# Rework of the raw-semaphore pairwise-interaction kernel: 128-row tiles, four two-row input buffers loaded from the scalar queue, four large output chunks, unrolled engine programs and a primed PSUM hand-off

A Trainium2 kernel in raw Bass, reviewed for correctness before it was run.

## The reference

~~~python
import numpy as np
import jax
import jax.numpy as jnp
def _softmax(x, axis=-1):
    return jax.nn.softmax(x, axis=axis)
def _gelu(x):
    return jax.nn.gelu(x, approximate=True)
def _silu(x):
    return jax.nn.silu(x)
def _sigmoid(x):
    return jax.nn.sigmoid(x)
def _layernorm(x, axis=-1, eps=1e-05):
    m = jnp.mean(x, axis=axis, keepdims=True)
    v = jnp.var(x, axis=axis, keepdims=True)
    return (x - m) / jnp.sqrt(v + eps)
def _scatter_add(tgt, idx, src, axis=0):
    return tgt.at[idx].add(src)
def _segment_sum(src, seg, n):
    return jax.ops.segment_sum(src, seg, n)
kernel_name = 'mk_rec_standalone_d1_rec_r8_e301df'
def setup_inputs(seed: int=0):
    np.random.seed(seed)
    _w = jnp.asarray
    def _rec_inputs():
        import jax
        import jax.numpy as jnp
        _rk = jax.random.key(seed)
        r_x = -0.000392918 + 0.999932 * jax.random.normal(jax.random.fold_in(_rk, 1), (2048, 32, 64), jnp.float32)
        return r_x
    r_x = _rec_inputs()
    def _L0_rec_setup():
        import jax, jax.numpy as jnp
        import numpy as np
        B, F, E = (1024, 32, 64)
        key = jax.random.key(seed)
        k1, k2 = jax.random.split(key)
        x = jax.random.normal(k1, (B, F, E), dtype=jnp.float32)
        W = jax.random.normal(k2, (E, E), dtype=jnp.float32) * (1.0 / np.sqrt(E))
        return {'x': x, 'W': W}
    _L0_rec_all = _L0_rec_setup()
    _L0_rec_in = {k: v for k, v in _L0_rec_all.items() if k in ('W',)}
    del _L0_rec_all
    return {'r_x': r_x, 'L0_rec_W': _L0_rec_in['W']}
def reference(r_x, L0_rec_W):
    import jax
    import jax.numpy as jnp
    def _L0_rec_ref(x, W):
        import jax, jax.numpy as jnp
        import numpy as np
        B, F, E = (1024, 32, 64)
        f = x.shape[1]
        i_idx, j_idx = jnp.triu_indices(f, k=1)
        xw = jnp.einsum('bfe,ed->bfd', x, W)
        return xw[:, i_idx, :] * x[:, j_idx, :]
    y = _L0_rec_ref(r_x, L0_rec_W)
    return y
_drawn_inputs = setup_inputs
def setup_inputs(seed=0):
    import zlib
    import numpy as np
    out = dict(_drawn_inputs(seed))
    spreads = {}
    factors = {}
    for name, (base, spread) in spreads.items():
        noise = np.random.default_rng([zlib.crc32(name.encode()), seed]).standard_normal(out[name].shape)
        drawn = base * np.exp(spread * noise) if base else spread * noise
        out[name] = jnp.asarray(drawn.astype(out[name].dtype))
    for name, factor in factors.items():
        out[name] = (out[name] * factor).astype(out[name].dtype)
    return out
~~~

## The kernel before

This version passed the check below.

~~~python
from contextlib import ExitStack
import concourse.bass as bass
from concourse import mybir
ALU = mybir.AluOpType
F32 = mybir.dt.float32
LANES = 128
ROWS = 2
GROUP = 2
SLOTS = 8
CUTS = (0, 8, 16, 32)
def pair_pieces(F, chunk_pairs):
    chunks = [[] for _ in range(F * (F - 1) // 2 // chunk_pairs)]
    at = 0
    for i in range(F - 1):
        j = i + 1
        while j < F:
            place = at % chunk_pairs
            n = min(F - j, chunk_pairs - place)
            chunks[at // chunk_pairs].append((i, j, n, place))
            at += n
            j += n
    return chunks
def pairwise_interaction_kernel(nc: bass.Bass, x: bass.AP, W: bass.AP, out: bass.AP):
    B, F, E = x.shape
    PAIRS = F * (F - 1) // 2
    TILES = B // (LANES * ROWS)
    GROUPS = F // GROUP
    CHUNK = F - 1
    CHUNKS = PAIRS // CHUNK
    LAPS = CHUNKS // SLOTS
    PARTS = len(CUTS) - 1
    EARLY = CUTS[-2] - 1
    chunks = pair_pieces(F, CHUNK)
    assert B % (LANES * ROWS * 2) == 0 and PAIRS % CHUNK == 0 and CHUNKS % SLOTS == 0
    BANK = 512
    assert 2 * E == LANES and ROWS * GROUP * E <= BANK and F % GROUP == 0 and TILES >= 4
    assert CUTS[0] == 0 and CUTS[-1] == F and all(cut % GROUP == 0 for cut in CUTS)
    x_tiles = x.rearrange("(t r p) f e -> t p r f e", p=LANES, r=ROWS)
    out_tiles = out.rearrange("(t r p) q e -> t p r (q e)", p=LANES, r=ROWS)
    with ExitStack() as ctx:
        def sb(name, shape):
            return ctx.enter_context(nc.sbuf_tensor(name, shape, F32))
        def psum(name, shape):
            return ctx.enter_context(nc.psum_tensor(name, shape, F32))
        def sem(name):
            return ctx.enter_context(nc.semaphore(name))
        x_sb = [sb(f"x_sb{n}", [LANES, ROWS, F, E]) for n in range(2)]
        xw_sb = [sb(f"xw_sb{n}", [LANES, ROWS, F, E]) for n in range(2)]
        out_ring = [sb(f"out_ring{n}", [LANES, ROWS, CHUNK * E]) for n in range(SLOTS)]
        W_sb = sb("W_sb", [LANES, E])
        identity = sb("identity", [LANES, LANES])
        xT_sb = [sb(f"xT_sb{n}", [LANES, ROWS, GROUP // 2, LANES]) for n in range(2)]
        xT_ps = [psum(f"xT_ps{n}", [LANES, ROWS, GROUP // 2, LANES]) for n in range(2)]
        xw_bank = [[psum(f"xw_bank{n}_{odd}", [LANES, BANK]) for odd in range(2)] for n in range(2)]
        xw_ps = [[bank[:, 0:ROWS * GROUP // 2 * E].rearrange("p (r m e) -> p r m e", r=ROWS, e=E) for bank in banks]
                 for banks in xw_bank]
        W_landed = sem("W_landed")
        identity_zeroed = sem("identity_zeroed")
        identity_ready = sem("identity_ready")
        x_landed = [[sem(f"x_landed{n}_{part}") for part in range(PARTS)] for n in range(2)]
        transposed = sem("transposed")
        xT_copied = sem("xT_copied")
        projected = sem("projected")
        xw_copied = sem("xw_copied")
        chunk_ready = sem("chunk_ready")
        early_ready = sem("early_ready")
        early_stored = sem("early_stored")
        stored = [sem(f"stored{n}") for n in range(SLOTS)]
        block = ctx.enter_context(nc.Block())
        @block.gpsimd
        def _(pool):
            nc.gpsimd.memset(identity[:], 0.0).then_inc(identity_zeroed, 1)
            pool.wait_ge(identity_zeroed, 1)
            nc.gpsimd.affine_select(out=identity[:], in_=identity[:], compare_op=ALU.not_equal, fill=1.0,
                                    base=0, pattern=[[-1, LANES]], channel_multiplier=1).then_inc(identity_ready, 1)
        @block.sync
        def _(sp):
            def load_x(t, buf):
                for part in range(PARTS):
                    f0, f1 = CUTS[part:part + 2]
                    sp.dma_start(x_sb[buf][:, :, f0:f1, :],
                                 x_tiles[t, :, :, f0:f1, :]).then_inc(x_landed[buf][part], 16)
            def store_chunk(t, c, skip=0):
                sp.wait_ge(chunk_ready, t * CHUNKS + c + 1)
                sp.dma_start(out_tiles[t, :, :, (c * CHUNK + skip) * E:(c + 1) * CHUNK * E],
                             out_ring[c % SLOTS][:, :, skip * E:]).then_inc(stored[c % SLOTS], 16)
            def store_then_load(k, buf, first=False):
                t = 2 * k + buf
                for c in range(CHUNKS):
                    store_chunk(t, c, skip=EARLY if first and c == 0 else 0)
                load_x(t + 2, buf)
            load_x(0, 0)
            load_x(1, 1)
            sp.wait_ge(early_ready, 1)
            sp.dma_start(out_tiles[0, :, :, 0:EARLY * E],
                         out_ring[0][:, :, 0:EARLY * E]).then_inc(early_stored, 16)
            for buf in range(2):
                store_then_load(0, buf, first=buf == 0)
            with sp.Fori(1, TILES // 2 - 1) as k:
                for buf in range(2):
                    store_then_load(k, buf)
            for t in range(TILES - 2, TILES):
                for c in range(CHUNKS):
                    store_chunk(t, c)
            sp.wait_ge(early_stored, 16)
            for slot in range(SLOTS):
                sp.wait_ge(stored[slot], 16 * TILES * LAPS)
        @block.tensor
        def _(pe):
            def tile(k, buf, first):
                t = 2 * k + buf
                def transpose_group(g):
                    if g * GROUP in CUTS:
                        pe.wait_ge(x_landed[buf][CUTS.index(g * GROUP)], 16 * (k + 1))
                    for r in range(ROWS):
                        for m in range(GROUP // 2):
                            f = g * GROUP + 2 * m
                            two = x_sb[buf][:, r, f:f + 2, :].rearrange("p f e -> p (f e)")
                            last = nc.tensor.transpose(xT_ps[g % 2][:, r, m, :], two, identity[:])
                    last.then_inc(transposed, 1)
                def project_group(g):
                    pe.wait_ge(xT_copied, t * GROUPS + g + 1)
                    if not (first and g < 2):
                        pe.wait_ge(xw_copied, 2 * (t * GROUPS + max(g - 1, 0)))
                    for r in range(ROWS):
                        for m in range(GROUP // 2):
                            for odd in range(2):
                                rows = slice(odd * E, (odd + 1) * E)
                                last = nc.tensor.matmul(xw_ps[g % 2][odd][:, r, m, :],
                                                        xT_sb[g % 2][rows, r, m, :], W_sb[rows, :],
                                                        start=True, stop=True)
                    last.then_inc(projected, 1)
                transpose_group(0)
                for g in range(GROUPS):
                    if g + 1 < GROUPS:
                        transpose_group(g + 1)
                    if first and g == 0:
                        pe.wait_ge(W_landed, 32)
                    project_group(g)
            pe.wait_ge(identity_ready, 1)
            for buf in range(2):
                tile(0, buf, first=buf == 0)
            with pe.Fori(1, TILES // 2) as k:
                for buf in range(2):
                    tile(k, buf, first=False)
        @block.scalar
        def _(act):
            def tile(k, buf, first):
                t = 2 * k + buf
                def copy_xT(g):
                    act.wait_ge(transposed, t * GROUPS + g + 1)
                    nc.scalar.copy(xT_sb[g % 2][:], xT_ps[g % 2][:]).then_inc(xT_copied, 1)
                def copy_xw(g):
                    act.wait_ge(projected, t * GROUPS + g + 1)
                    for odd in range(2):
                        nc.scalar.copy(xw_sb[buf][:, :, g * GROUP + odd:(g + 1) * GROUP:2, :],
                                       xw_ps[g % 2][odd]).then_inc(xw_copied, 1)
                copy_xT(0)
                for g in range(GROUPS):
                    if g + 1 < GROUPS:
                        copy_xT(g + 1)
                    copy_xw(g)
                if not first:
                    act.wait_ge(chunk_ready, t * CHUNKS)
            for odd in range(2):
                act.dma_start(W_sb[odd * E:(odd + 1) * E, :], W).then_inc(W_landed, 16)
            for buf in range(2):
                tile(0, buf, first=buf == 0)
            with act.Fori(1, TILES // 2) as k:
                for buf in range(2):
                    tile(k, buf, first=False)
        @block.vector
        def _(dve):
            def tile(k, buf, first):
                t = 2 * k + buf
                def multiply(slot, i, j, n, place):
                    return nc.vector.tensor_tensor(
                        slot[:, :, place:place + n, :],
                        xw_sb[buf][:, :, i:i + 1, :].to_broadcast([LANES, ROWS, n, E]),
                        x_sb[buf][:, :, j:j + n, :], ALU.mult)
                for c in range(CHUNKS):
                    if not (first and c < SLOTS):
                        dve.wait_ge(stored[c % SLOTS], 16 * (t * LAPS + c // SLOTS))
                    if first and c == SLOTS:
                        dve.wait_ge(early_stored, 16)
                    slot = out_ring[c % SLOTS][:].rearrange("p r (q e) -> p r q e", e=E)
                    for i, j, n, place in chunks[c]:
                        if i % GROUP == 0 and j == i + 1:
                            dve.wait_ge(xw_copied, 2 * (t * GROUPS + i // GROUP + 1))
                        if i == 0:
                            for part in range(PARTS):
                                dve.wait_ge(x_landed[buf][part], 16 * (k + 1))
                                if first or part == PARTS - 1:
                                    n = CUTS[part + 1] - j
                                    last = multiply(slot, i, j, n, place)
                                    j, place = j + n, place + n
                                    if first and part == PARTS - 2:
                                        last.then_inc(early_ready, 1)
                        else:
                            last = multiply(slot, i, j, n, place)
                    last.then_inc(chunk_ready, 1)
            for buf in range(2):
                tile(0, buf, first=buf == 0)
            with dve.Fori(1, TILES // 2) as k:
                for buf in range(2):
                    tile(k, buf, first=False)
def kernel(r_x, L0_rec_W):
    import numpy as _np
    import concourse.bacc as _bacc
    from concourse import mybir as _mybir
    from concourse.bass_utils import run_bass_kernel_spmd as _run
    nc = _bacc.Bacc("TRN2", target_bir_lowering=False, num_devices=1)
    arrays, args = {}, []
    for name, a in (("x", r_x), ("W", L0_rec_W)):
        a = _np.ascontiguousarray(a)
        arrays[f"in_{name}_dram"] = a
        args.append(nc.dram_tensor(f"in_{name}_dram", a.shape, _mybir.dt.from_np(a.dtype), kind="ExternalInput").ap())
    batch, features, width = arrays["in_x_dram"].shape
    out = nc.dram_tensor("out_dram", (batch, features * (features - 1) // 2, width), _mybir.dt.float32,
                         kind="ExternalOutput").ap()
    pairwise_interaction_kernel(nc, *args, out)
    r = _run(nc, [arrays], core_ids=[0])
    return r.results[0]["out_dram"]
~~~

## The change

The kernel multiplies every projected feature row xW[i] by every later feature row x[j]. This version works on sixteen tiles of 128 batch rows. It loads two consecutive batch rows per partition into one of four x buffers from the ACT queue, and stores each tile as four chunks of 124 pairs from the SP queue. SP, ACT and DVE are fully unrolled, while PE keeps one two-trip loop over eight tiles. An initial credit on `xw_copied` lets every PE trip use the same wait formula, with no special first tile.

~~~diff
--- before.py
+++ after.py
@@ -4,11 +4,12 @@
 ALU = mybir.AluOpType
 F32 = mybir.dt.float32
 LANES = 128
 ROWS = 2
-GROUP = 2
-SLOTS = 8
-CUTS = (0, 8, 16, 32)
+XBUFS = 4
+GROUP = 4
+CHUNKS = 4
+XW_PRIME = 4
 def pair_pieces(F, chunk_pairs):
     chunks = [[] for _ in range(F * (F - 1) // 2 // chunk_pairs)]
     at = 0
     for i in range(F - 1):
@@ -22,51 +23,45 @@
     return chunks
 def pairwise_interaction_kernel(nc: bass.Bass, x: bass.AP, W: bass.AP, out: bass.AP):
     B, F, E = x.shape
     PAIRS = F * (F - 1) // 2
-    TILES = B // (LANES * ROWS)
+    TILES = B // LANES
+    LOADS = TILES // ROWS
     GROUPS = F // GROUP
-    CHUNK = F - 1
-    CHUNKS = PAIRS // CHUNK
-    LAPS = CHUNKS // SLOTS
-    PARTS = len(CUTS) - 1
-    EARLY = CUTS[-2] - 1
+    HALF = GROUP // 2
+    CHUNK = PAIRS // CHUNKS
+    LAP = XBUFS * ROWS
     chunks = pair_pieces(F, CHUNK)
-    assert B % (LANES * ROWS * 2) == 0 and PAIRS % CHUNK == 0 and CHUNKS % SLOTS == 0
-    BANK = 512
-    assert 2 * E == LANES and ROWS * GROUP * E <= BANK and F % GROUP == 0 and TILES >= 4
-    assert CUTS[0] == 0 and CUTS[-1] == F and all(cut % GROUP == 0 for cut in CUTS)
-    x_tiles = x.rearrange("(t r p) f e -> t p r f e", p=LANES, r=ROWS)
-    out_tiles = out.rearrange("(t r p) q e -> t p r (q e)", p=LANES, r=ROWS)
+    assert B % (LANES * ROWS) == 0 and PAIRS % CHUNKS == 0 and TILES % LAP == 0
+    assert 2 * E == LANES and F % GROUP == 0 and GROUP % 2 == 0 and GROUPS % 2 == 0
+    x_loads = x.rearrange("(g p r) f e -> g p r f e", p=LANES, r=ROWS)
+    out_tiles = out.rearrange("(g p r) q e -> g r p (q e)", p=LANES, r=ROWS)
     with ExitStack() as ctx:
         def sb(name, shape):
             return ctx.enter_context(nc.sbuf_tensor(name, shape, F32))
         def psum(name, shape):
             return ctx.enter_context(nc.psum_tensor(name, shape, F32))
         def sem(name):
             return ctx.enter_context(nc.semaphore(name))
-        x_sb = [sb(f"x_sb{n}", [LANES, ROWS, F, E]) for n in range(2)]
-        xw_sb = [sb(f"xw_sb{n}", [LANES, ROWS, F, E]) for n in range(2)]
-        out_ring = [sb(f"out_ring{n}", [LANES, ROWS, CHUNK * E]) for n in range(SLOTS)]
+        x_sb = [sb(f"x_sb{n}", [LANES, ROWS, F, E]) for n in range(XBUFS)]
+        xw_sb = [sb(f"xw_sb{n}", [LANES, F, E]) for n in range(2)]
+        out_ring = [sb(f"out_ring{n}", [LANES, CHUNK * E]) for n in range(CHUNKS)]
         W_sb = sb("W_sb", [LANES, E])
         identity = sb("identity", [LANES, LANES])
-        xT_sb = [sb(f"xT_sb{n}", [LANES, ROWS, GROUP // 2, LANES]) for n in range(2)]
-        xT_ps = [psum(f"xT_ps{n}", [LANES, ROWS, GROUP // 2, LANES]) for n in range(2)]
-        xw_bank = [[psum(f"xw_bank{n}_{odd}", [LANES, BANK]) for odd in range(2)] for n in range(2)]
-        xw_ps = [[bank[:, 0:ROWS * GROUP // 2 * E].rearrange("p (r m e) -> p r m e", r=ROWS, e=E) for bank in banks]
-                 for banks in xw_bank]
+        xT_sb = [sb(f"xT_sb{n}", [LANES, HALF, LANES]) for n in range(2)]
+        xT_ps = [psum(f"xT_ps{n}", [LANES, HALF, LANES]) for n in range(2)]
+        xw_bank = [[psum(f"xw_bank{n}_{odd}", [LANES, 512]) for odd in range(2)] for n in range(2)]
+        xw_ps = [[bank[:, 0:HALF * E].rearrange("p (m e) -> p m e", e=E) for bank in banks] for banks in xw_bank]
         W_landed = sem("W_landed")
         identity_zeroed = sem("identity_zeroed")
         identity_ready = sem("identity_ready")
-        x_landed = [[sem(f"x_landed{n}_{part}") for part in range(PARTS)] for n in range(2)]
+        x_landed = [[sem(f"x_landed{n}_{r}") for r in range(ROWS if n == 0 else 1)] for n in range(XBUFS)]
         transposed = sem("transposed")
         xT_copied = sem("xT_copied")
         projected = sem("projected")
         xw_copied = sem("xw_copied")
         chunk_ready = sem("chunk_ready")
-        early_ready = sem("early_ready")
-        early_stored = sem("early_stored")
-        stored = [sem(f"stored{n}") for n in range(SLOTS)]
+        stored = [sem(f"stored{n}") for n in range(CHUNKS)]
         block = ctx.enter_context(nc.Block())
         @block.gpsimd
         def _(pool):
             nc.gpsimd.memset(identity[:], 0.0).then_inc(identity_zeroed, 1)
@@ -74,137 +69,97 @@
             nc.gpsimd.affine_select(out=identity[:], in_=identity[:], compare_op=ALU.not_equal, fill=1.0,
                                     base=0, pattern=[[-1, LANES]], channel_multiplier=1).then_inc(identity_ready, 1)
         @block.sync
         def _(sp):
-            def load_x(t, buf):
-                for part in range(PARTS):
-                    f0, f1 = CUTS[part:part + 2]
-                    sp.dma_start(x_sb[buf][:, :, f0:f1, :],
-                                 x_tiles[t, :, :, f0:f1, :]).then_inc(x_landed[buf][part], 16)
-            def store_chunk(t, c, skip=0):
-                sp.wait_ge(chunk_ready, t * CHUNKS + c + 1)
-                sp.dma_start(out_tiles[t, :, :, (c * CHUNK + skip) * E:(c + 1) * CHUNK * E],
-                             out_ring[c % SLOTS][:, :, skip * E:]).then_inc(stored[c % SLOTS], 16)
-            def store_then_load(k, buf, first=False):
-                t = 2 * k + buf
+            for t in range(TILES):
+                g, r = divmod(t, ROWS)
                 for c in range(CHUNKS):
-                    store_chunk(t, c, skip=EARLY if first and c == 0 else 0)
-                load_x(t + 2, buf)
-            load_x(0, 0)
-            load_x(1, 1)
-            sp.wait_ge(early_ready, 1)
-            sp.dma_start(out_tiles[0, :, :, 0:EARLY * E],
-                         out_ring[0][:, :, 0:EARLY * E]).then_inc(early_stored, 16)
-            for buf in range(2):
-                store_then_load(0, buf, first=buf == 0)
-            with sp.Fori(1, TILES // 2 - 1) as k:
-                for buf in range(2):
-                    store_then_load(k, buf)
-            for t in range(TILES - 2, TILES):
-                for c in range(CHUNKS):
-                    store_chunk(t, c)
-            sp.wait_ge(early_stored, 16)
-            for slot in range(SLOTS):
-                sp.wait_ge(stored[slot], 16 * TILES * LAPS)
+                    sp.wait_ge(chunk_ready, t * CHUNKS + c + 1)
+                    sp.dma_start(out_tiles[g, r, :, c * CHUNK * E:(c + 1) * CHUNK * E],
+                                 out_ring[c][:]).then_inc(stored[c], 16)
+            for slot in range(CHUNKS):
+                sp.wait_ge(stored[slot], 16 * TILES)
         @block.tensor
         def _(pe):
-            def tile(k, buf, first):
-                t = 2 * k + buf
-                def transpose_group(g):
-                    if g * GROUP in CUTS:
-                        pe.wait_ge(x_landed[buf][CUTS.index(g * GROUP)], 16 * (k + 1))
+            def transpose_group(buf, r, g):
+                for m in range(HALF):
+                    f = g * GROUP + 2 * m
+                    two = x_sb[buf][:, r, f:f + 2, :].rearrange("p f e -> p (f e)")
+                    last = nc.tensor.transpose(xT_ps[g % 2][:, m, :], two, identity[:])
+                last.then_inc(transposed, 1)
+            def project_group(t, g):
+                pe.wait_ge(xT_copied, t * GROUPS + g + 1)
+                pe.wait_ge(xw_copied, XW_PRIME + 2 * (t * GROUPS + g - 1))
+                for m in range(HALF):
+                    for odd in range(2):
+                        rows = slice(odd * E, (odd + 1) * E)
+                        last = nc.tensor.matmul(xw_ps[g % 2][odd][:, m, :], xT_sb[g % 2][rows, m, :], W_sb[rows, :],
+                                                start=True, stop=True)
+                last.then_inc(projected, 1)
+            pe.wait_ge(identity_ready, 1)
+            pe.wait_ge(W_landed, 32)
+            with pe.Fori(0, TILES // LAP) as k:
+                for buf in range(XBUFS):
                     for r in range(ROWS):
-                        for m in range(GROUP // 2):
-                            f = g * GROUP + 2 * m
-                            two = x_sb[buf][:, r, f:f + 2, :].rearrange("p f e -> p (f e)")
-                            last = nc.tensor.transpose(xT_ps[g % 2][:, r, m, :], two, identity[:])
-                    last.then_inc(transposed, 1)
-                def project_group(g):
-                    pe.wait_ge(xT_copied, t * GROUPS + g + 1)
-                    if not (first and g < 2):
-                        pe.wait_ge(xw_copied, 2 * (t * GROUPS + max(g - 1, 0)))
+                        t = k * LAP + (buf * ROWS + r)
+                        if r < len(x_landed[buf]):
+                            pe.wait_ge(x_landed[buf][r], 16 * (k + 1))
+                        transpose_group(buf, r, 0)
+                        for g in range(GROUPS):
+                            if g + 1 < GROUPS:
+                                transpose_group(buf, r, g + 1)
+                            project_group(t, g)
+        @block.scalar
+        def _(act):
+            def load(g):
+                buf = g % XBUFS
+                if buf == 0:
                     for r in range(ROWS):
-                        for m in range(GROUP // 2):
-                            for odd in range(2):
-                                rows = slice(odd * E, (odd + 1) * E)
-                                last = nc.tensor.matmul(xw_ps[g % 2][odd][:, r, m, :],
-                                                        xT_sb[g % 2][rows, r, m, :], W_sb[rows, :],
-                                                        start=True, stop=True)
-                    last.then_inc(projected, 1)
-                transpose_group(0)
+                        act.dma_start(x_sb[0][:, r], x_loads[g, :, r]).then_inc(x_landed[0][r], 16)
+                else:
+                    act.dma_start(x_sb[buf][:], x_loads[g]).then_inc(x_landed[buf][0], 16)
+            def copy_xT(t, g):
+                act.wait_ge(transposed, t * GROUPS + g + 1)
+                nc.scalar.copy(xT_sb[g % 2][:], xT_ps[g % 2][:]).then_inc(xT_copied, 1)
+            def copy_xw(t, g):
+                act.wait_ge(projected, t * GROUPS + g + 1)
+                for odd in range(2):
+                    nc.scalar.copy(xw_sb[t % 2][:, g * GROUP + odd:(g + 1) * GROUP:2, :],
+                                   xw_ps[g % 2][odd]).then_inc(xw_copied, 1)
+            for odd in range(2):
+                act.dma_start(W_sb[odd * E:(odd + 1) * E, :], W).then_inc(W_landed, 16)
+            for g in range(XBUFS):
+                load(g)
+            act.sem_inc(xw_copied, XW_PRIME)
+            for t in range(TILES):
+                copy_xT(t, 0)
+                if t >= 2:
+                    act.wait_ge(chunk_ready, (t - 1) * CHUNKS)
+                    done, r = divmod(t - 2, ROWS)
+                    if r == ROWS - 1 and done + XBUFS < LOADS:
+                        load(done + XBUFS)
                 for g in range(GROUPS):
                     if g + 1 < GROUPS:
-                        transpose_group(g + 1)
-                    if first and g == 0:
-                        pe.wait_ge(W_landed, 32)
-                    project_group(g)
-            pe.wait_ge(identity_ready, 1)
-            for buf in range(2):
-                tile(0, buf, first=buf == 0)
-            with pe.Fori(1, TILES // 2) as k:
-                for buf in range(2):
-                    tile(k, buf, first=False)
-        @block.scalar
-        def _(act):
-            def tile(k, buf, first):
-                t = 2 * k + buf
-                def copy_xT(g):
-                    act.wait_ge(transposed, t * GROUPS + g + 1)
-                    nc.scalar.copy(xT_sb[g % 2][:], xT_ps[g % 2][:]).then_inc(xT_copied, 1)
-                def copy_xw(g):
-                    act.wait_ge(projected, t * GROUPS + g + 1)
-                    for odd in range(2):
-                        nc.scalar.copy(xw_sb[buf][:, :, g * GROUP + odd:(g + 1) * GROUP:2, :],
-                                       xw_ps[g % 2][odd]).then_inc(xw_copied, 1)
-                copy_xT(0)
-                for g in range(GROUPS):
-                    if g + 1 < GROUPS:
-                        copy_xT(g + 1)
-                    copy_xw(g)
-                if not first:
-                    act.wait_ge(chunk_ready, t * CHUNKS)
-            for odd in range(2):
-                act.dma_start(W_sb[odd * E:(odd + 1) * E, :], W).then_inc(W_landed, 16)
-            for buf in range(2):
-                tile(0, buf, first=buf == 0)
-            with act.Fori(1, TILES // 2) as k:
-                for buf in range(2):
-                    tile(k, buf, first=False)
+                        copy_xT(t, g + 1)
+                    copy_xw(t, g)
         @block.vector
         def _(dve):
-            def tile(k, buf, first):
-                t = 2 * k + buf
-                def multiply(slot, i, j, n, place):
-                    return nc.vector.tensor_tensor(
-                        slot[:, :, place:place + n, :],
-                        xw_sb[buf][:, :, i:i + 1, :].to_broadcast([LANES, ROWS, n, E]),
-                        x_sb[buf][:, :, j:j + n, :], ALU.mult)
+            for t in range(TILES):
+                load, r = divmod(t, ROWS)
+                buf = load % XBUFS
                 for c in range(CHUNKS):
-                    if not (first and c < SLOTS):
-                        dve.wait_ge(stored[c % SLOTS], 16 * (t * LAPS + c // SLOTS))
-                    if first and c == SLOTS:
-                        dve.wait_ge(early_stored, 16)
-                    slot = out_ring[c % SLOTS][:].rearrange("p r (q e) -> p r q e", e=E)
+                    if t > 0:
+                        dve.wait_ge(stored[c], 16 * t)
+                    slot = out_ring[c][:].rearrange("p (q e) -> p q e", e=E)
                     for i, j, n, place in chunks[c]:
+                        if i == 0 and r < len(x_landed[buf]):
+                            dve.wait_ge(x_landed[buf][r], 16 * (load // XBUFS + 1))
                         if i % GROUP == 0 and j == i + 1:
-                            dve.wait_ge(xw_copied, 2 * (t * GROUPS + i // GROUP + 1))
-                        if i == 0:
-                            for part in range(PARTS):
-                                dve.wait_ge(x_landed[buf][part], 16 * (k + 1))
-                                if first or part == PARTS - 1:
-                                    n = CUTS[part + 1] - j
-                                    last = multiply(slot, i, j, n, place)
-                                    j, place = j + n, place + n
-                                    if first and part == PARTS - 2:
-                                        last.then_inc(early_ready, 1)
-                        else:
-                            last = multiply(slot, i, j, n, place)
+                            dve.wait_ge(xw_copied, XW_PRIME + 2 * (t * GROUPS + i // GROUP + 1))
+                        last = nc.vector.tensor_tensor(
+                            slot[:, place:place + n, :], xw_sb[t % 2][:, i:i + 1, :].to_broadcast([LANES, n, E]),
+                            x_sb[buf][:, r, j:j + n, :], ALU.mult)
                     last.then_inc(chunk_ready, 1)
-            for buf in range(2):
-                tile(0, buf, first=buf == 0)
-            with dve.Fori(1, TILES // 2) as k:
-                for buf in range(2):
-                    tile(k, buf, first=False)
 def kernel(r_x, L0_rec_W):
     import numpy as _np
     import concourse.bacc as _bacc
     from concourse import mybir as _mybir
~~~

## The check

The check is the build for the chip, then a run in the instruction-level simulator with its race detector on. The run must end, and the outputs must be finite and agree with the reference within bounds. The ways it can end:

A. it passes
B. a data race: two accesses to the same memory (SBUF, PSUM or DRAM) that nothing orders, a PSUM bank conflict among them
C. a semaphore race: a wait that different increments can meet, or an increment or clear that is not ordered with a wait and can change what the wait sees
D. deadlock or hang: instructions wait on each other for ever, whether the build finds the cycle, the simulator stops, or the run times out
E. NaN or inf turns up in an output or on the way
F. wrong values: finite, but they differ from the reference by more than the check allows
G. a read of memory that was never written or still holds another tile's data, or an access out of bounds
H. the build refuses the kernel: no space, an operand or instruction that the hardware rules do not allow, or a check of the builder such as low-precision accumulation
I. the chip stops the program with an error

## The review, before the run

Constants: TILES=16, LOADS=8, GROUPS=8, HALF=2, CHUNK=124, LAP=8, two PE trips. G = 8t+g numbers the groups over the whole run.

**SBUF space.** This is the tightest budget.
- `x_sb` takes 4×16384 bytes, `xw_sb` 2×8192 and `out_ring` 4×31744.
- `W_sb` takes 256, `identity` 512 and `xT_sb` 2×1024.
- The sum is 211712 bytes per partition. The Trainium skill's SBUF page gives 224 KiB less 16 KiB of descriptor scratch, which is 212992.
- That leaves 1280 bytes, so it fits unless some other reservation exceeds this. The old version used about 191 KiB.

**`xw_copied` with the credit.** `act.sem_inc(xw_copied, XW_PRIME)` adds 4 before any copy is issued in the same ACT stream.
- PE waits for `XW_PRIME + 2 * (t * GROUPS + g - 1)`, which is 2 at G=0, 4 at G=1 and 6 at G=2.
- The first two are met by the credit. G=2 needs both copies of group 0, the previous user of `xw_ps[0]`.
- In general the wait covers groups 0..G-2, exactly what reusing the bank pair needs. GROUPS is even, so parity holds across tiles.
- DVE waits for 4+2(G+1), which is both copies of its group.
- At k=0, g=0 the inner term is -1, but the final value is 2. That is harmless under ordinary or wrapping arithmetic.
- The final count is 4+256=260; the old version already reached 256.

**`xT_ps` and `xT_sb`.**
- Before `transpose_group(g+1)`, PE has run `project_group(g-1)`, which waited for `xT_copied` of G-1. That was the earlier user of the same PSUM tensor.
- Before `copy_xT(t, g+1)`, ACT has passed the `projected` wait for G-1, so `xT_sb` is free.
- Both hold over the tile boundary.
- `xT_ps` tensors are still 1 KiB and `xw_bank` still full banks. Even and odd row tiles still write different banks, so the bank layout is as before.

**`xw_sb[t % 2]`.** ACT runs `act.wait_ge(chunk_ready, (t - 1) * CHUNKS)` before the first `copy_xw` of tile t. That count means DVE has finished tile t-2, the previous reader.

**`x_sb` reuse.**
- The reload is issued at odd t. At t=3, `chunk_ready` ≥ 8 means tiles 0 and 1 are done, and load 4 goes to buffer 0.
- PE's reads are ordered too, because ACT has waited on `projected` through both tiles.
- Loads 4..7 are issued at t=3, 5, 7, 9, well before tiles 8, 10, 12, 14 need them.
- Each `x_landed` semaphore has one DMA in flight. Lap waits are 16 and 32 on both PE and DVE.
- For buffers 1..3 the r=0 wait covers both rows. Buffer 0 has a semaphore per row.

**`out_ring[c]`.** DVE waits `stored[c]` ≥ 16t. SP waits `chunk_ready` ≥ 4t+c+1. The final wait is 16×16=256, which equals the increments.

**Deadlock.** ACT in tile t waits for DVE tile t-2, whose projections ACT has already copied. SP only follows DVE. The first PE projection needs the credit, both W loads (32) and the first `xT` copy, none of which waits on it.

**Layouts.**
- Input and output use the same `(g p r)` split.
- `g*GROUP+odd : (g+1)*GROUP : 2` selects f = 4g+2m+odd, matching the matmul output.
- `pair_pieces` keeps row-major upper-triangle order. Row 0's 31 pairs lie in one piece, so the x wait is never skipped.
- Every group start has one piece with `j == i + 1`, so every group is waited for.
- An output row is 31744 contiguous bytes, below 64 KiB.

**Reads and numerics.** Every PSUM and SBUF element read has been written. Arithmetic stays fp32, with no accumulation across matmuls.

Least trust: the 1280 spare SBUF bytes, then the `sem_inc` by 4 and the register expression that passes through -1.

A 0.80, B 0.03, C 0.04, D 0.02, E 0.005, F 0.015, G 0.01, H 0.07, I 0.01.

Forecast: A.

## The result

The version passed the check. It also gave the right result on a Trainium2 chip.

## Why

**SBUF space.** The tiles take 65536 (`x_sb`) + 16384 (`xw_sb`) + 126976 (`out_ring`) + 256 + 512 + 2048 = 211712 bytes per partition. The build accepted that. Two full two-row `xw_sb` buffers, as before, would have added 16384 bytes and passed even the full 212992. The exact limit the builder enforces is not shown.

**The credit on `xw_copied`.** PE waits for `XW_PRIME + 2 * (t * GROUPS + g - 1)`. With G = 8t+g this is 2 at G=0 and 4 at G=1.
- In code order, PE's first `project_group` waits on `xw_copied`, and ACT's first `copy_xw` waits on `projected`, which that projection raises. No copy can come first, so only `act.sem_inc(xw_copied, XW_PRIME)` can meet the wait for 2.
- From G=2 on, the wait needs both copies of groups 0..G-2, the last of which is the previous user of that bank pair.
- Without the `sem_inc`, PE and ACT would wait on each other for ever. With the `sem_inc` but without `XW_PRIME` in the formulas, PE's wait could be met two groups early, so the bank pair would rest only on PE's `xT_copied` wait and on ACT issuing `copy_xw` of G-2 before `copy_xT` of G, and DVE could read `xw_sb` too early. Neither was run.
- By the arithmetic a credit of 2 would also do, because the first wait would then be 0 (not run).

**`xw_sb` and `x_sb` reuse.** One line guards both: `act.wait_ge(chunk_ready, (t - 1) * CHUNKS)`.
- It means DVE has finished tiles 0..t-2. Tile t-2 is the last reader of `xw_sb[t % 2]`, and at odd t it is also the last row of the load whose buffer is refilled.
- PE's reads of that buffer are over as well, since ACT has passed `projected` for every group of tile t-1.
- `(t - 2) * CHUNKS` would let ACT write and reload under DVE's reads (not run).
- Loads 4..7 are issued at t=3, 5, 7 and 9 and needed at tiles 8, 10, 12 and 14.

**The transpose pair.** PE writes `xT_ps` for group g+1 only after `project_group` of g-1, whose wait on `xT_copied` shows that ACT has read the same tensor. ACT writes `xT_sb` for g+1 only after `copy_xw` of g-1 waited on `projected`. GROUPS = 8 is even, so the parity carries over the tile boundary.

**Row tiles.** The matmuls for `odd` 0 and 1 take partitions 0-63 and 64-127. They write `xw_ps[g % 2][odd]`, which lie in separate 2 KiB tensors. The Trainium skill's PSUM page says that writes from different row tiles of one tiling mode into one bank and quadrant at the same time collide, so one shared tensor would have been at risk.

**Input semaphores.** Each `x_landed` has one DMA in flight, and the waits are 16 and then 32. Buffer 0 has one semaphore per row. For the others, `if r < len(x_landed[buf])` waits at r=0 for the DMA that brings both rows, and program order covers r=1.

**Output ring.** DVE waits for `stored[c]` at 16t before writing chunk c again. SP waits for `chunk_ready` at 4t+c+1. The closing wait of 256 equals 16 tiles of 16.

**Layout.** `x_loads` and `out_tiles` split the batch with the same `(g p r)`, so each row returns to its own place. Keeping the old `(t r p)` on one side only would have given finite, misplaced values (not run).

**Not settled.** The two `xT_ps` tensors are 1 KiB each, and nothing printed shows whether they share a bank. If they did, PE could transpose into one while ACT reads the other. The passing check and the right result on the chip speak against it, but the allocator's rule is not shown.

## On a chip

This version also gave the right result on a Trainium2 chip, so the question is answered for that run only. The Trainium skill's PSUM page says that colliding engine accesses depend on overlap in time and can return wrong data, and a simulator pass cannot fix the overlap that a chip will have. No count of chip runs or seeds is shown.

## The review in hindsight

The forecast of A was right. The deciding step was counting each shared wait in global group numbers: "In general the wait covers groups 0..G-2, exactly what reusing the bank pair needs." Together with the `chunk_ready` count for tile t-2, it closed the new reuse paths, and the SBUF sum of 211712 bytes was worked out rather than guessed.

One step is thinner than it reads. "Even and odd row tiles still write different banks, so the bank layout is as before" settles `xw_bank` by its size, but for the two 1 KiB `xT_ps` tensors it leans on the earlier version having passed. The sizes are indeed unchanged, so the inference is fair, yet the allocator's placement was not shown.

The review ordered the credit by its place in the ACT stream. A stronger argument was available: no copy can happen before the first projection, and that projection needs the credit.

## What to carry to other kernels

When a semaphore is given a starting credit, check that every waiter's formula includes it, and that the first wait can be met by the credit alone. When buffers change count or size, sum the bytes per partition and restate each reuse wait as "which earlier tile has finished", for every engine that reads the buffer. When one wait guards two buffers, check it against the last reader of each.
